# A change to a kernel

A Trainium2 kernel in raw Bass. Each change is traced through the code before it is run; then its result is given, and at the end why.

## The inputs

From the reference program:

~~~python
kernel_name = 'mk_gnn_preln_d4_gnn_r32_1c4498'
~~~

The reference program's inputs, by name, type and shape:

~~~text
x: float32 [3125, 256]
src: int32 [53125]
dst: int32 [53125]
edge_type_64: int32 [53125]
edge_weight: float32 [53125]
L0_gnn_weight: float32 [256, 256]
L0_gnn_attn_l: float32 [4, 64]
L0_gnn_attn_r: float32 [4, 64]
L1_gnn_W1: float32 [256, 256]
L1_gnn_b1: float32 [256]
L1_gnn_W2: float32 [256, 256]
L1_gnn_b2: float32 [256]
L2_gnn_query_emb: float32 [256]
L2_gnn_Wq: float32 [256, 256]
L2_gnn_bq: float32 [256]
L2_gnn_Wk: float32 [256, 256]
L2_gnn_bk: float32 [256]
L2_gnn_Wv: float32 [256, 256]
L2_gnn_bv: float32 [256]
L2_gnn_rel_w: float32 [64, 64]
L2_gnn_Wo: float32 [256, 256]
L2_gnn_bo: float32 [256]
L2_gnn_gamma: float32 [256]
L2_gnn_beta: float32 [256]
L3_gnn_W1: float32 [4, 256, 256]
L3_gnn_b1: float32 [4, 256]
L3_gnn_W2: float32 [4, 256, 64]
L3_gnn_b2: float32 [4, 64]
L3_gnn_A1: float32 [4, 129, 129]
L3_gnn_ab1: float32 [4, 129]
L3_gnn_A2: float32 [4, 129, 1]
L3_gnn_ab2: float32 [4, 1]
~~~

## The kernel

This version passes the check below. Parts that the changes do not touch are left out, as marked.

~~~python
from contextlib import ExitStack
import concourse.bass as bass
from concourse import mybir
ALU = mybir.AluOpType
ACT = mybir.ActivationFunctionType
AX = mybir.AxisListType
F32 = mybir.dt.float32
BF16 = mybir.dt.bfloat16
I32 = mybir.dt.int32
N = 3125
D = 256
E = 53125
H = 4
HD = 64
NB = 25
NR = 125
REL = 64
ATT = 2 * HD + 1
HA = H * ATT
EC = 416
ELAST = E - 127 * EC
NKEY = NB + 1
UT = 2
NU = (E + NB * (128 * UT - 1)) // (128 * UT)
RING = 4
AHEAD = 3
NT = UT * (NU + 1 + AHEAD)
NIT = NU // RING
# ... lines 29 to 36 left out
        self.eng, self.sem, self.n, self.i, self.per, self.inner = eng, sem, 0, None, 0, 0
# ... lines 38 to 46 left out
        self.i, self.per, self.inner = i, per, 0
# ... lines 48 to 50 left out
class Phase:
# ... lines 52 to 56 left out
    def sb(self, name, shape, dt=F32):
        return self.ctx.enter_context(self.nc.sbuf_tensor(f"{self.name}_{name}", shape, dt))
    def psum(self, name, shape, dt=F32):
        return self.ctx.enter_context(self.nc.psum_tensor(f"{self.name}_{name}", shape, dt))
    def sem(self, name):
        self.sems.append(self.nc.alloc_semaphore(f"{self.name}_{name}"))
        return self.sems[-1]
# ... lines 64 to 69 left out
def at(i, k, c):
    return i * k + c
# ... lines 72 to 92 left out
def wait_for(eng, sem, value):
    if not isinstance(value, int) or value > 0:
        eng.wait_ge(sem, value)
def stage_indices(act, index, slots, got, staged):
    def body(i):
        for k in range(RING):
            wait_for(act, got[k], at(i, 16 * UT, 0))
            act.copy(slots[:, k, :], index[:, bass.ds((i * RING + k) * UT, UT)]).then_inc(staged, 1)
    each_round(act, NIT, body)
def in_slots(i, k, ahead):
    return i * RING + (k + ahead), (k + ahead) % RING
def stage_ahead(act, index, slots, got, staged, i, k, ahead=AHEAD):
# ... lines 105 to 115 stand in the diff
                                        bass.IndirectOffsetOnAxis(ap=slots[:, k, j:j + 1], axis=0)).then_inc(got[k], 16)
    each_round(pool, NIT, body)
def turned_tile(ps, j):
    return tile_slot(ps, j)[:, 0:2 * NR].rearrange("p (k n) -> p k n", k=2)
def turn_and_multiply(pe, slots, ident, ps_turned, turned_slots, weights, ps_product, sems):
    filled, turned, turned_taken, multiplied, product_taken = sems
    nw = len(weights)
    for s in (turned, turned_taken):
        pe.sem_inc(s, TG)
    for s in (multiplied, product_taken):
        pe.sem_inc(s, TG * nw)
    with pe.Fori(0, NB // TG) as g:
# ... lines 128 to 134 left out
        for j in range(TG):
            pe.wait_ge(turned_taken, at(g, TG, TG + j + 1))
            for m in range(nw):
# ... lines 138 to 142 left out
                last.then_inc(multiplied, 1)
def feed_products(dve, fill, take, slots, ps_turned, turned_slots, ps_product, sems, nw=1):
    filled, turned, turned_taken, multiplied, product_taken = sems
    with dve.Fori(0, NB // TG) as g:
        for j in range(TG):
            dve.wait_ge(turned, at(g, TG, j + 1))
            fill(g * TG + j, slots[:, j, :]).then_inc(filled, 1)
        for j in range(TG):
            dve.wait_ge(turned, at(g, TG, TG + j + 1))
            dve.wait_ge(multiplied, at(g, TG * nw, (j + 1) * nw))
            dve.tensor_copy(turned_slots[:, j, :, :], turned_tile(ps_turned, j)).then_inc(turned_taken, 1)
        for p in range(TG * nw):
            dve.wait_ge(multiplied, at(g, TG * nw, TG * nw + p + 1))
            take(g * TG + p // nw, p % nw, tile_slot(ps_product, p)[0:NR, :]).then_inc(product_taken, 1)
# ... lines 157 to 166 stand in the diff
    rec_dst = nc.dram_tensor("rec_dst", (128 * NT, RW), F32).ap()
    top = ExitStack()
    with top:
        c = {}
        c["x"] = top.enter_context(nc.sbuf_tensor("x_nodes", [NR, NB, D], F32))
        c["iota"] = top.enter_context(nc.sbuf_tensor("iota", [128, 256], F32))
        c["row"] = top.enter_context(nc.sbuf_tensor("row", [128, 1], F32))
        c["ident"] = top.enter_context(nc.sbuf_tensor("ident", [128, 128], F32))
        c["bucket"] = top.enter_context(nc.sbuf_tensor("bucket", [128, 2, NU + AHEAD], I32))
        sort_edges_and_layer_0(nc, t, c, rec_src, rec_dst)
        c["record"] = top.enter_context(nc.sbuf_tensor("edge_records", [128, 2, NT, RW], F32))
# ... lines 178 to 186 left out
def sort_edges_and_layer_0(nc, t, c, rec_src, rec_dst):
    with Phase(nc, "sort") as phase:
        sb, sem = phase.sb, phase.sem
        iota, row, ident, bucket = c["iota"], c["row"], c["ident"], c["bucket"]
# ... lines 191 to 194 left out
        before = sb("before", [128, 128])
# ... lines 196 to 198 left out
        count = arena[:, NKEY * EC:2 * NKEY * EC].rearrange("p (b e) -> p b e", b=NKEY)
# ... lines 200 to 228 left out
        ps = phase.psum("ps_counts", [128, 512], F32)
# ... lines 230 to 234 left out
        dstep = sem("dstep")
# ... lines 236 to 244 left out
        turned = sem("turned")
        turned_taken = sem("turned_taken")
        multiplied = sem("multiplied")
# ... lines 248 to 253 left out
        staged = sem("staged")
# ... lines 255 to 452 left out
def layer_1(nc, t, c, rec_src, rec_dst):
    tab_h = nc.dram_tensor("tab_h", (N, D), F32).ap()
    x, iota, ident = c["x"], c["iota"], c["ident"]
    with Phase(nc, "l1") as phase:
        sb, sem = phase.sb, phase.sem
        h = sb("h", [NR, NB, D])
        square = sb("square", [NR, NB, D])
        acc = sb("acc", [NR, NB, D + 1])
# ... lines 461 to 464 left out
        slots = sb("slots", [NR, TG, D])
        turned_slots = sb("turned_slots", [128, TG, 2, NR])
        idx_slot = sb("idx_slot", [128, RING, UT], I32)
        rows = sb("rows", [128, RING, UT, D + 1])
        sel = sb("sel", [128, RING, UT, 128])
        ps = phase.psum("ps", [128, 8, 512], F32)
        ps_turned, ps_product, ps_sum = ps[:, 0:4], ps[:, 4:7], ps[:, 0:4]
        records_loaded, w_loaded, w_turned, w_ready = sem("records_loaded"), sem("w_loaded"), sem("w_turned"), sem("w_ready")
        dstep, var_ready, std_ready, h_ready, h_stored = (sem(n) for n in ("dstep", "var_ready", "std_ready", "h_ready", "h_stored"))
        others_ready = sem("others_ready")
        dense = [[sem(f"{n}{k}") for n in ("filled", "turned", "turned_taken", "multiplied", "product_taken")] for k in range(2)]
        staged, apart, sel_ready, summed, added = (sem(n) for n in ("staged", "apart", "sel_ready", "summed", "added"))
        got = [sem(f"got{k}") for k in range(RING)]
# ... lines 478 to 509 left out
            def body(i):
                for k in range(RING):
                    pe.wait_ge(sel_ready, at(i, RING, k + 1))
                    wait_for(pe, added, at(i, RING, k + 1 - RING))
                    pe.wait_ge(got[k], at(i, 16 * UT, 16 * UT))
                    for j in range(UT):
                        last = pe.matmul(ps_sum[0:NR, k, 0:D + 1], sel[:, k, j, 0:NR], rows[:, k, j, :],
                                         start=(j == 0), stop=(j == UT - 1))
                    last.then_inc(summed, 1)
# ... lines 519 to 522 left out
        def _(dve):
# ... lines 524 to 532 left out
            dve.sem_inc(h_ready, 1)
# ... lines 534 to 538 left out
            step(dve.tensor_tensor(x[:], x[:], bias[:, 0, :].unsqueeze(1).to_broadcast([NR, NB, D]), ALU.add))
            feed_products(dve, lambda b, slot: dve.tensor_copy(slot, h[:, b, :]), add_to_x, slots, ps_turned, turned_slots, ps_product, dense[0])
            def body(i):
                for k in range(RING):
                    wait_for(dve, summed, at(i, RING, k + 1 - RING))
# ... lines 544 to 551 stand in the diff
            step(dve.tensor_scalar(total, acc[:, :, D], 1.0, None, ALU.max))
            step(dve.reciprocal(total, total))
            step(dve.tensor_tensor(acc[:, :, 0:D], acc[:, :, 0:D], wide(total), ALU.mult))
            feed_products(dve, lambda b, slot: dve.tensor_copy(slot, acc[:, b, 0:D]), add_to_x, slots, ps_turned, turned_slots, ps_product, dense[1])
def layer_2(nc, t, c):
    with Phase(nc, "l2") as phase:
        sb = phase.sb
# ... lines 559 to 561 left out
        b["score"] = sb("score", [128, NT, H])
        b["top"] = sb("top", [NR, NB, H])
# ... lines 564 to 568 left out
def layer_2_scores(nc, t, c, b):
    x, iota, ident = c["x"], c["iota"], c["ident"]
    record, bucket = c["record"][:, 1], c["bucket"][:, 1]
    with Phase(nc, "l2a") as phase:
        sb, sem = phase.sb, phase.sem
        h, v, score = b["h"], b["v"], b["score"]
# ... lines 575 to 579 left out
        rel = sb("rel", [REL, HD])
        rel_wide = sb("rel_wide", [REL, H, HD])
        slots = sb("slots", [NR, TG, D])
        turned_slots = sb("turned_slots", [128, TG, 2, NR])
        idx_slot = sb("idx_slot", [128, RING, UT], I32)
# ... lines 585 to 591 stand in the diff
        nodes_ready, k_stored, others_ready = sem("nodes_ready"), sem("k_stored"), sem("others_ready")
# ... lines 593 to 599 stand in the diff
        def _(sp):
            for k, name in enumerate("qkv"):
                sp.dma_start(w[:, k], t[f"L2_gnn_W{name}"].rearrange("(k p) d -> p k d", p=128)).then_inc(w_loaded, 16)
# ... lines 603 to 609 left out
        def _(pool):
            pool.wait_ge(k_stored, 32)
            gather_rows(pool, b["tab_k"], idx_slot, lambda k, j: rows[:, k, j, :], got, staged, apart, keys_ready)
        @block.scalar
        def _(act):
            act.wait_ge(var_ready, 1)
            act.activation(stats[:, 2, :], stats[:, 1, :], ACT.Sqrt).then_inc(std_ready, 1)
# ... lines 617 to 631 stand in the diff
            pe.wait_ge(w_loaded, 128)
            turn_and_multiply(pe, slots, ident, ps_turned, turned_slots, [w[:, k] for k in range(3)], ps_product, dense)
            pe.wait_ge(nodes_ready, 1)
            def turn(i, k, ahead):
                u, slot = in_slots(i, k, ahead)
                pe.wait_ge(sel_ready, at(i, RING, k + ahead + 1))
                wait_for(pe, sel_turned_ready, at(i, RING, k + ahead - 1))
                for j in range(UT):
                    for half in range(2):
                        last = pe.transpose(ps[:, slot % 2, (2 * j + half) * 128:(2 * j + half + 1) * 128],
# ... lines 642 to 665 stand in the diff
            step = Steps(dve, dstep)
            dve.memset(sel[:], 0.0)
            step(dve.memset(score[:], 0.0))
# ... lines 669 to 677 left out
            feed_products(dve, lambda n, slot: dve.tensor_tensor(slot, h[:, n, :], bias[:, 3, :], ALU.add),
                          lambda n, m, product: dve.tensor_tensor(nodes[m][:, n, :], product, bias[:, m, :], ALU.add),
                          slots, ps_turned, turned_slots, ps_product, dense, nw=3)
            dve.sem_inc(nodes_ready, 1)
            def select(i, k, ahead):
                u, slot = in_slots(i, k, ahead)
                wait_for(dve, sel_turned_ps, at(i, RING, k + ahead + 1 - RING))
                for j in range(UT):
                    tile = u * UT + j
# ... lines 687 to 705 stand in the diff
    record, bucket = c["record"][:, 1], c["bucket"][:, 1]
    parts = 3 * UT * H
    with Phase(nc, "l2b") as phase:
        sb, sem = phase.sb, phase.sem
# ... lines 710 to 716 left out
        barred = sb("barred", [128, 2, UT, 128], BF16)
        piece_rows = sb("piece_rows", [parts, 2, 128], BF16)
        unit_top = sb("unit_top", [NR, 2, H])
# ... lines 720 to 727 stand in the diff
            def body(i):
                for k in range(RING):
                    act.wait_ge(turned, at(i, RING, k + 1))
                    wait_for(act, laid, at(i, RING, k - 1))
                    act.activation(barred[:, k % 2], ps_turned[:, k % 2, 0:UT * 128].rearrange("p (j n) -> p j n", j=UT),
                                   ACT.Identity, bias=negative[:, 0:1], scale=BIG)
                    act.copy(piece_rows[:, k % 2], ps_turned[0:parts, k % 2, UT * 128:(UT + 1) * 128]).then_inc(rows_ready, 1)
            each_round(act, NIT, body)
        @block.tensor
        def _(pe):
            def turn(i, k, ahead):
                u, slot = in_slots(i, k, ahead)
                pe.wait_ge(sel_ready, at(i, RING, k + ahead + 1))
                wait_for(pe, rows_ready, at(i, RING, k + ahead - 1))
                for j in range(UT):
                    pe.transpose(ps_turned[:, slot % 2, j * 128:(j + 1) * 128], sel[:, slot, j, :], ident_b[:])
                pe.transpose(ps_turned[0:parts, slot % 2, UT * 128:(UT + 1) * 128], piece_slot[:, slot, :], ident_b[:]).then_inc(turned, 1)
            def body(i):
# ... lines 746 to 752 stand in the diff
                                  start=True, stop=False)
                        for hd in range(H):
                            last = pe.matmul(bank[:, hd * 128:(hd + 1) * 128], pick[:, j * H + hd, :], piece_rows[:, k % 2],
                                             start=False, stop=(hd == H - 1))
                    last.then_inc(laid, 1)
            turn(0, 0, 0)
            each_round(pe, NIT, body)
        @block.vector
        def _(dve):
# ... lines 762 to 777 left out
            def select(i, k, ahead):
                u, slot = in_slots(i, k, ahead)
                wait_for(dve, turned, at(i, RING, k + ahead + 1 - RING))
                dve.tensor_copy(piece_slot[:, slot, :], pieces[:, bass.ds(u, 1)].rearrange("p o n k -> p (o n k)"))
# ... lines 782 to 801 stand in the diff
    record, bucket = c["record"][:, 1], c["bucket"][:, 1]
    with Phase(nc, "l2c") as phase:
        sb, sem = phase.sb, phase.sem
        h, v, score, top = b["h"], b["v"], b["score"], b["top"]
        acc = sb("acc", [NR, NB, D + H])
# ... lines 807 to 810 left out
        slots = sb("slots", [NR, TG, D])
        turned_slots = sb("turned_slots", [128, TG, 2, NR])
        idx_slot = sb("idx_slot", [128, RING, UT], I32)
        rows = sb("rows", [128, RING, UT, D])
        sel = sb("sel", [128, RING, UT, 128])
        sel_turned = sb("sel_turned", [128, 2, UT, 128])
        shifted = sb("shifted", [128, 2, UT, H])
        weighted = sb("weighted", [128, RING, UT, D + H])
        ps = phase.psum("ps", [128, 8, 512], F32)
        ps_turned, ps_product = ps[:, 0:4], ps[:, 4:7]
        w_loaded, dstep, var_ready, std_ready = (sem(n) for n in ("w_loaded", "dstep", "var_ready", "std_ready"))
        dense = [sem(n) for n in ("filled", "turned", "turned_taken", "multiplied", "product_taken")]
        staged, apart, sel_ready, sel_turned_ps, sel_turned_ready = (
            sem(n) for n in ("staged", "apart", "sel_ready", "sel_turned_ps", "sel_turned_ready"))
        top_rows, shifted_ready, exp_ready, weighted_ready, summed, added = (
            sem(n) for n in ("top_rows", "shifted_ready", "exp_ready", "weighted_ready", "summed", "added"))
        got = [sem(f"got{k}") for k in range(RING)]
# ... lines 828 to 837 left out
        def _(act):
            def take(i, k, ahead):
                u, slot = in_slots(i, k, ahead)
                act.wait_ge(sel_turned_ps, at(i, RING, k + ahead + 1))
                wait_for(act, top_rows, at(i, RING, k + ahead - 1))
                act.copy(sel_turned[:, slot % 2], ps[:, slot % 2, 0:UT * 128].rearrange("p (j n) -> p j n", j=UT)).then_inc(sel_turned_ready, 1)
            def exponentials(i, k, ahead):
                u, slot = in_slots(i, k, ahead)
                act.wait_ge(shifted_ready, at(i, RING, k + ahead + 1))
                wait_for(act, summed, at(i, RING, k + ahead + 1 - RING))
                act.activation(weighted[:, slot, :, D:D + H], shifted[:, slot % 2], ACT.Exp, scale=1.0 / HD ** 0.5).then_inc(exp_ready, 1)
# ... lines 849 to 860 stand in the diff
            act.activation(stats[:, 2, :], stats[:, 1, :], ACT.Sqrt).then_inc(std_ready, 1)
        @block.tensor
        def _(pe):
            def turn(i, k, ahead):
                u, slot = in_slots(i, k, ahead)
                pe.wait_ge(sel_ready, at(i, RING, k + ahead + 1))
                wait_for(pe, sel_turned_ready, at(i, RING, k + ahead - 1))
# ... lines 868 to 899 stand in the diff
        def _(dve):
            step = Steps(dve, dstep)
            step(dve.memset(acc[:], 0.0))
            def select(i, k, ahead):
                u, slot = in_slots(i, k, ahead)
                wait_for(dve, summed, at(i, RING, k + ahead + 1 - RING))
                for j in range(UT):
                    last = select_nodes(dve, sel[:, slot, j, :], iota, record, u * UT + j)
                last.then_inc(sel_ready, 1)
            def shift(i, k, ahead):
                u, slot = in_slots(i, k, ahead)
                dve.wait_ge(top_rows, at(i, RING, k + ahead + 1))
                wait_for(dve, exp_ready, at(i, RING, k + ahead - 1))
                dve.tensor_tensor(shifted[:, slot % 2], score[:, bass.ds(u * UT, UT), :],
                                  ps[:, 2 + slot % 2, 0:UT * H].rearrange("p (j h) -> p j h", j=UT), ALU.subtract).then_inc(shifted_ready, 1)
            def weigh(i, k):
                dve.wait_ge(exp_ready, at(i, RING, k + 1))
                wait_for(dve, summed, at(i, RING, k + 1 - RING))
                dve.wait_ge(got[k], at(i, 16 * UT, 16 * UT))
                for j in range(UT):
                    last = dve.tensor_tensor(weighted[:, k, j, 0:D].rearrange("p (h d) -> p h d", h=H),
                                             rows[:, k, j, :].rearrange("p (h d) -> p h d", h=H),
# ... lines 922 to 938 stand in the diff
            step(dve.tensor_tensor(total, total, empty[:], ALU.add))
            step(dve.reciprocal(total, total))
            for n in range(NB):
                rest = v[:, n, :].rearrange("p (h d) -> p h d", h=H)
                sums = acc[:, n, 0:D].rearrange("p (h d) -> p h d", h=H)
                dve.tensor_tensor(rest, rest, empty[:, n, :].unsqueeze(2).to_broadcast([NR, H, HD]), ALU.mult)
# ... lines 945 to 959 left out
def layer_3(nc, t, c):
    with ExitStack() as ctx:
        b = {}
        b["tab_dst"] = nc.dram_tensor("tab_dst", (N, HA), F32).ap()
        b["tab_feats"] = nc.dram_tensor("tab_feats", (N, D), F32).ap()
        b["score"] = ctx.enter_context(nc.sbuf_tensor("l3_score", [128, NT, H], F32))
        with nc.sbuf_tensor("l3_hid_src", [NR + 1, NB, HA], F32) as hid_src:
# ... lines 967 to 970 left out
def layer_3_nodes(nc, t, c, b):
    x, ident = c["x"], c["ident"]
    hid_src = b["hid_src"]
    with Phase(nc, "l3a") as phase:
        sb, sem = phase.sb, phase.sem
# ... lines 976 to 983 left out
        slots = sb("slots", [NR, TG, D])
# ... lines 985 to 989 left out
        ps = phase.psum("ps", [128, 8, 512], F32)
        PARTS = ((0, 3), (3, 5))
        w_loaded, dstep, var_ready, std_ready = (sem(n) for n in ("w_loaded", "dstep", "var_ready", "std_ready"))
        bias_turned, bias_ready = sem("bias_turned"), sem("bias_ready")
        filled, turned, turned_taken, hidden_ps, hidden_ready, feats_ps, feats_ready, node_ps, node_taken = (
            sem(n) for n in ("filled", "turned", "turned_taken", "hidden_ps", "hidden_ready", "feats_ps", "feats_ready",
                             "node_ps", "node_taken"))
        rows_ready, rows_stored, edge_row_loaded = sem("rows_ready"), sem("rows_stored"), sem("edge_row_loaded")
# ... lines 998 to 1033 left out
            def body(g):
                for hd in range(H):
                    act.wait_ge(hidden_ps, at(g, H, hd + 1))
                    wait_for(act, feats_ps, at(g, H, hd))
                    for m in range(2):
                        for s, (lo, hi) in enumerate(PARTS):
                            last = act.activation(hidden[:, m, lo:hi, :], ps[:, 2 * m + s, 0:(hi - lo) * NR].rearrange("p (j n) -> p j n", n=NR),
                                                  ACT.Relu, bias=b1[:, hd, m:m + 1])
                    last.then_inc(hidden_ready, 1)
                    take_feats(g, hd)
# ... lines 1044 to 1089 left out
        def _(dve):
# ... lines 1091 to 1101 left out
            def body(g):
# ... lines 1103 to 1123 left out
                dve.sem_inc(rows_ready, 1)
            each_round(dve, groups, body)
def layer_3_scores(nc, t, c, b):
    iota, ident = c["iota"], c["ident"]
    record, bucket = c["record"][:, 0], c["bucket"][:, 0]
    with Phase(nc, "l3b") as phase:
        sb, sem = phase.sb, phase.sem
        score, hid_src = b["score"], b["hid_src"]
        a2 = sb("a2", [128, HA])
        idx_slot = sb("idx_slot", [128, RING, UT], I32)
        rows = sb("rows", [128, RING, UT, HA])
        sel = sb("sel", [128, RING, UT, 128])
        sel_turned = sb("sel_turned", [128, 2, UT, 128])
        hid = sb("hid", [128, 2, UT, HA])
        dots = sb("dots", [128, 2, UT, H])
        ps = phase.psum("ps", [128, 6, 512], F32)
# ... lines 1140 to 1146 stand in the diff
        def _(sp):
# ... lines 1148 to 1154 stand in the diff
                u, slot = in_slots(i, k, ahead)
                act.wait_ge(sel_turned_ps, at(i, RING, k + ahead + 1))
                wait_for(act, src_ps, at(i, RING * UT, (k + ahead - 1) * UT))
                act.copy(sel_turned[:, slot % 2], ps[:, slot % 2, 0:UT * 128].rearrange("p (j n) -> p j n", j=UT)).then_inc(sel_turned_ready, 1)
            def body(i):
# ... lines 1160 to 1166 stand in the diff
                stage_ahead(act, c["other"][:, 0], idx_slot, got, staged, 0, u, 0)
            take(0, 0, 0)
            each_round(act, NIT, body)
        @block.tensor
        def _(pe):
            def turn(i, k, ahead):
                u, slot = in_slots(i, k, ahead)
                pe.wait_ge(sel_ready, at(i, RING, k + ahead + 1))
                wait_for(pe, sel_turned_ready, at(i, RING, k + ahead - 1))
                for j in range(UT):
# ... lines 1177 to 1191 stand in the diff
            turn(0, 0, 1)
            each_round(pe, NIT, body)
        @block.vector
        def _(dve):
            dve.memset(sel[:], 0.0)
            dve.memset(score[:], 0.0).then_inc(dstep, 1)
            dve.wait_ge(dstep, 1)
            dve.wait_ge(a2_loaded, 16)
            def select(i, k, ahead):
                u, slot = in_slots(i, k, ahead)
                wait_for(dve, sel_turned_ps, at(i, RING, k + ahead + 1 - RING))
                for j in range(UT):
                    select_nodes(dve, sel[:, slot, j, 0:NR], iota, record, u * UT + j)
                dve.tensor_copy(sel[:, slot, :, NR], record[:, bass.ds(u * UT, UT), 2]).then_inc(sel_ready, 1)
            def dot(i, k):
                slot = k % 2
                dve.wait_ge(relu_ready, at(i, RING, k + 1))
                for j in range(UT):
                    for hd in range(H):
# ... lines 1211 to 1238 stand in the diff
    record, bucket = c["record"][:, 0], c["bucket"][:, 0]
    with Phase(nc, "l3c") as phase:
        sb, sem = phase.sb, phase.sem
        score = b["score"]
        acc = sb("acc", [NR, NB, D + H])
        bias = sb("bias", [128, H])
        barred = sb("barred", [128, NT])
        top = sb("top", [128, 2, H])
        idx_slot = sb("idx_slot", [128, RING, UT], I32)
        rows = sb("rows", [128, RING, UT, D])
        sel = sb("sel", [128, RING, UT, 128])
        weighted = sb("weighted", [128, RING, UT, D + H])
        ps = phase.psum("ps", [128, RING, 512], F32)
        bias_loaded, dstep, top_ready, tops_ready, shifted_ready, exp_ready = (
            sem(n) for n in ("bias_loaded", "dstep", "top_ready", "tops_ready", "shifted_ready", "exp_ready"))
        staged, apart, sel_ready, weights_ready, weighted_ready, summed, added = (
            sem(n) for n in ("staged", "apart", "sel_ready", "weights_ready", "weighted_ready", "summed", "added"))
        got = [sem(f"got{k}") for k in range(RING)]
# ... lines 1257 to 1272 left out
            def body(i):
                for k in range(RING):
                    wait_for(act, summed, at(i, RING, k + 1 - RING))
                    act.copy(weighted[:, k, :, D:D + H], score[:, bass.ds((i * RING + k) * UT, UT), :]).then_inc(weights_ready, 1)
                    stage_ahead(act, c["other"][:, 0], idx_slot, got, staged, i, k)
# ... lines 1278 to 1280 left out
            def body(i):
                for k in range(RING):
                    pe.wait_ge(sel_ready, at(i, RING, k + 1))
                    pe.wait_ge(weighted_ready, at(i, RING, k + 1))
                    pe.wait_ge(weights_ready, at(i, RING, k + 1))
                    wait_for(pe, added, at(i, RING, k + 1 - RING))
                    for j in range(UT):
                        last = pe.matmul(ps[0:NR, k, 0:D + H], sel[:, k, j, 0:NR], weighted[:, k, j, :],
                                         start=(j == 0), stop=(j == UT - 1))
                    last.then_inc(summed, 1)
            each_round(pe, NIT, body)
        @block.vector
        def _(dve):
# ... lines 1294 to 1300 left out
            dve.tensor_reduce(top[:, 0, :], score[:].rearrange("p t h -> p h t"), AX.X, ALU.max).then_inc(top_ready, 1)
            dve.wait_ge(tops_ready, 1)
            dve.tensor_tensor(score[:], score[:], top[:, 1, :].unsqueeze(1).to_broadcast([128, NT, H]), ALU.subtract).then_inc(shifted_ready, 1)
            dve.wait_ge(exp_ready, 1)
            def select(i, k, ahead):
                u, slot = in_slots(i, k, ahead)
                wait_for(dve, summed, at(i, RING, k + ahead + 1 - RING))
                for j in range(UT):
# ... lines 1309 to 1314 stand in the diff
                    dve.wait_ge(got[k], at(i, 16 * UT, 16 * UT))
                    for j in range(UT):
                        last = dve.tensor_tensor(weighted[:, k, j, 0:D].rearrange("p (h d) -> p h d", h=H),
                                                 rows[:, k, j, :].rearrange("p (h d) -> p h d", h=H),
                                                 score[:, bass.ds((i * RING + k) * UT + j, 1), :].rearrange("p o h -> p (o h)")
# ... lines 1320 to 1330 stand in the diff
            step(dve.reciprocal(total, total))
            for n in range(NB):
                sums = acc[:, n, 0:D].rearrange("p (h d) -> p h d", h=H)
                last = dve.tensor_tensor(sums, sums, total[:, n, :].unsqueeze(2).to_broadcast([NR, H, HD]), ALU.mult)
# ... lines 1335 to 1355 left out
~~~

## The check

Each version is built for the chip and then run in the instruction-level simulator with its race detector on. The run must end, and the outputs must be finite and agree with the reference within bounds. A version can fail by a data race, a semaphore race, a deadlock, NaN or inf, wrong values, a read of memory that it has not written, or a refusal by the build. The simulator fills memory that was never written with NaN and refuses most reads of bytes that still belong to an earlier tile. The race detector takes semaphore waits and drains, with what follows from them, as order. Queue order serves between TensorE's matmuls and transposes, except in the row-tile case below; on another engine it does not order a compute instruction's write after an earlier compute instruction's read, whatever the distance. It also counts as data races, when nothing orders them, two engines on one PSUM bank and 32-partition quadrant, reads included; two matmuls from different row tiles of one tiling mode into one bank and quadrant; and two Pool instructions in which different Q7 cores both read or both write the same 16 partitions, the cores being counted from each operand's start partition. A wait on an engine's compute instruction covers its earlier compute instructions. Most reads of SBUF or PSUM bytes last written under another tensor's name are refused, padding included.

## Change 1, to the kernel above

~~~diff
--- before.py
+++ after.py
@@ -105,11 +105,11 @@
     u, slot = in_slots(i, k, ahead)
     wait_for(act, got[slot], at(i, 16 * UT, (k + ahead) // RING * 16 * UT))
     act.copy(slots[:, slot, :], index[:, bass.ds(u * UT, UT)]).then_inc(staged, 1)
-def gather_rows(pool, table, slots, rows, got, staged, apart, freed):
+def gather_rows(pool, table, slots, rows, got, staged, apart, freed, per=1):
     def body(i):
         for k in range(RING):
             pool.wait_ge(staged, at(i, RING, k + 1))
-            wait_for(pool, freed, at(i, RING, k + 1 - RING))
+            wait_for(pool, freed, at(i, RING * per, (k + 1 - RING) * per))
             pool.sem_inc(apart, 1)
             for j in range(UT):
                 pool.indirect_dma_start(rows(k, j), None, table,
@@ -157,10 +157,16 @@
     dve.wait_ge(product_taken, (NB + TG) * nw)
 def select_nodes(dve, out, iota, record, tile):
     return dve.tensor_scalar(out, iota[:, 0:out.shape[1]], record[:, bass.ds(tile, 1), 1], None, ALU.is_equal)
-def add_unit(dve, i, k, acc, sums, bucket, summed, added):
+def load_buckets(nc, engine, bucket, first, count=RING):
+    return nc.values_load_multi_w_load_instructions(bucket[0:1, bass.ds(first, count)], engines=(engine,),
+                                                    min_val=0, max_val=NB - 1)[1]
+def load_buckets_before(nc, engine, bucket, i):
+    if isinstance(i, int) and i == 0:
+        return (None,) + tuple(load_buckets(nc, engine, bucket, 0, RING - 1))
+    return load_buckets(nc, engine, bucket, i * RING - 1)
+def add_unit(dve, i, k, acc, sums, b, summed, added):
     dve.wait_ge(summed, at(i, RING, k + 1))
     wait_for(dve, added, at(i, RING, k))
-    b = dve.value_load(bucket[0:1, bass.ds(i * RING + k, 1)], min_val=0, max_val=NB - 1)
     dve.tensor_tensor(acc[:, bass.ds(b, 1), :], acc[:, bass.ds(b, 1), :], sums.unsqueeze(1), ALU.add).then_inc(added, 1)
 def make_program(nc, t, out, upto=4):
     rec_src = nc.dram_tensor("rec_src", (128 * NT, RW), F32).ap()
@@ -544,8 +550,9 @@
                     for j in range(UT):
                         last = select_nodes(dve, sel[:, k, j, 0:NR], iota, c["record"][:, 0], (i * RING + k) * UT + j)
                     last.then_inc(sel_ready, 1)
-                for k in range(RING):
-                    add_unit(dve, i, k, acc, ps_sum[0:NR, k, 0:D + 1], c["bucket"][:, 0], summed, added)
+                buckets = load_buckets(nc, mybir.EngineType.DVE, c["bucket"][:, 0], i * RING)
+                for k in range(RING):
+                    add_unit(dve, i, k, acc, ps_sum[0:NR, k, 0:D + 1], buckets[k], summed, added)
             each_round(dve, NIT, body)
             dve.wait_ge(added, NU)
             total = stats[:, 0, :]
@@ -585,7 +592,7 @@
         rows = sb("rows", [128, RING, UT, D])
         sel = sb("sel", [128, RING, UT, 256])
         sel_turned = sb("sel_turned", [128, 2, UT, 256])
-        q_rows = sb("q_rows", [128, 2, UT, D])
+        keys = sb("keys", [128, 2, UT, D])
         ps = phase.psum("ps", [128, 8, 512], F32)
         ps_turned, ps_product = ps[:, 0:4], ps[:, 4:7]
         w_loaded, dstep, var_ready, std_ready = (sem(n) for n in ("w_loaded", "dstep", "var_ready", "std_ready"))
@@ -593,7 +600,7 @@
         dense = [sem(n) for n in ("filled", "turned", "turned_taken", "multiplied", "product_taken")]
         staged, apart, sel_ready, sel_turned_ps, sel_turned_ready = (
             sem(n) for n in ("staged", "apart", "sel_ready", "sel_turned_ps", "sel_turned_ready"))
-        keys_ready, q_ready, multiplied, scored = (sem(n) for n in ("keys_ready", "q_ready", "e_multiplied", "scored"))
+        rows_ps, keys_ready, products_ready, scored = (sem(n) for n in ("rows_ps", "keys_ready", "products_ready", "scored"))
         got = [sem(f"got{k}") for k in range(RING)]
         block = phase.ctx.enter_context(nc.Block())
         @block.sync
@@ -617,15 +624,16 @@
             act.wait_ge(others_ready, 1)
             for u in range(AHEAD):
                 stage_ahead(act, c["other"][:, 1], idx_slot, got, staged, 0, u, 0)
+            def take(i, k, ahead):
+                u, slot = in_slots(i, k, ahead)
+                act.wait_ge(sel_turned_ps, at(i, RING, k + ahead + 1))
+                wait_for(act, rows_ps, at(i, RING, k + ahead - 1))
+                act.copy(sel_turned[:, slot % 2], ps[:, slot % 2].rearrange("p (j n) -> p j n", j=UT)).then_inc(sel_turned_ready, 1)
             def body(i):
                 for k in range(RING):
                     stage_ahead(act, c["other"][:, 1], idx_slot, got, staged, i, k)
-                    act.wait_ge(sel_turned_ps, at(i, RING, k + 1))
-                    wait_for(act, multiplied, at(i, RING, k - 1))
-                    act.copy(sel_turned[:, k % 2], ps[:, k % 2].rearrange("p (j n) -> p j n", j=UT)).then_inc(sel_turned_ready, 1)
-                    act.wait_ge(multiplied, at(i, RING, k + 1))
-                    wait_for(act, scored, at(i, RING, k - 1))
-                    act.copy(q_rows[:, k % 2], ps[:, 2 + k % 2].rearrange("p (j d) -> p j d", j=UT)).then_inc(q_ready, 1)
+                    take(i, k, 1)
+            take(0, 0, 0)
             each_round(act, NIT, body)
         @block.tensor
         def _(pe):
@@ -642,24 +650,20 @@
                                             sel[:, slot, j, half * 128:(half + 1) * 128], ident[:])
                 last.then_inc(sel_turned_ps, 1)
             def body(i):
-                for k in range(RING):
-                    turn(i, k, 1)
-                    wait_for(pe, scored, at(i, RING, k - 1))
-                    pe.wait_ge(got[k], at(i, 16 * UT, 16 * UT))
+                buckets = load_buckets(nc, mybir.EngineType.PE, bucket, i * RING)
+                for k in range(RING):
+                    turn(i, k, 2)
                     pe.wait_ge(sel_turned_ready, at(i, RING, k + 1))
+                    wait_for(pe, products_ready, at(i, RING, k - 1))
                     for j in range(UT):
-                        keys = ps[:, 4 + k % 2, j * D:(j + 1) * D]
-                        pe.matmul(keys, ident[:], rows[:, k, j, :], start=True, stop=False)
-                        last = pe.matmul(keys, sel_turned[0:REL, k % 2, j, 128:256],
-                                         rel_wide[:].rearrange("r h d -> r (h d)"), start=False, stop=True)
-                    last.then_inc(keys_ready, 1)
-                    wait_for(pe, q_ready, at(i, RING, k - 1))
-                    node_tile = pe.value_load(bucket[0:1, bass.ds(i * RING + k, 1)], min_val=0, max_val=NB - 1)
+                        pe.matmul(ps[:, 4 + k % 2, j * D:(j + 1) * D], sel_turned[0:REL, k % 2, j, 128:256],
+                                  rel_wide[:].rearrange("r h d -> r (h d)"), start=True, stop=True)
                     for j in range(UT):
                         last = pe.matmul(ps[:, 2 + k % 2, j * D:(j + 1) * D], sel_turned[0:NR, k % 2, j, 0:128],
-                                         q[:, bass.ds(node_tile, 1), :].rearrange("p o d -> p (o d)"), start=True, stop=True)
-                    last.then_inc(multiplied, 1)
+                                         q[:, bass.ds(buckets[k], 1), :].rearrange("p o d -> p (o d)"), start=True, stop=True)
+                    last.then_inc(rows_ps, 1)
             turn(0, 0, 0)
+            turn(0, 0, 1)
             each_round(pe, NIT, body)
         @block.vector
         def _(dve):
@@ -687,19 +691,27 @@
                     dve.tensor_scalar(sel[:, slot, j, 0:NR], iota[:, 0:NR], record[:, bass.ds(tile, 1), 1], None, ALU.is_equal)
                     last = dve.tensor_scalar(sel[:, slot, j, 128:128 + REL], iota[:, 0:REL], record[:, bass.ds(tile, 1), 2], None, ALU.is_equal)
                 last.then_inc(sel_ready, 1)
-            def body(i):
-                for k in range(RING):
-                    select(i, k, 2)
+            def reduce(i, k):
+                dve.wait_ge(products_ready, at(i, RING, k + 1))
+                dve.tensor_reduce(score[:, bass.ds((i * RING + k) * UT, UT), :],
+                                  keys[:, k % 2].rearrange("p j (h d) -> p (j h) d", h=H), AX.X, ALU.add).then_inc(scored, 1)
+            def body(i):
+                for k in range(RING):
+                    dve.wait_ge(rows_ps, at(i, RING, k + 1))
+                    dve.wait_ge(got[k], at(i, 16 * UT, 16 * UT))
+                    wait_for(dve, scored, at(i, RING, k - 1))
+                    dve.tensor_tensor(keys[:, k % 2], rows[:, k], ps[:, 4 + k % 2].rearrange("p (j d) -> p j d", j=UT),
+                                      ALU.add).then_inc(keys_ready, 1)
+                    if k or not isinstance(i, int):
+                        reduce(i, k - 1)
                     dve.wait_ge(keys_ready, at(i, RING, k + 1))
-                    dve.wait_ge(q_ready, at(i, RING, k + 1))
-                    keys = ps[:, 4 + k % 2].rearrange("p (j d) -> p j d", j=UT)
-                    dve.tensor_tensor(q_rows[:, k % 2], q_rows[:, k % 2], keys, ALU.mult).then_inc(dstep, 1)
-                    dve.wait_ge(dstep, at(i, RING, step.n + k + 1))
-                    dve.tensor_reduce(score[:, bass.ds((i * RING + k) * UT, UT), :],
-                                      q_rows[:, k % 2].rearrange("p j (h d) -> p (j h) d", h=H), AX.X, ALU.add).then_inc(scored, 1)
-            select(0, 0, 0)
-            select(0, 1, 0)
+                    dve.tensor_tensor(keys[:, k % 2], keys[:, k % 2], ps[:, 2 + k % 2].rearrange("p (j d) -> p j d", j=UT),
+                                      ALU.mult).then_inc(products_ready, 1)
+                    select(i, k, 3)
+            for u in range(3):
+                select(0, 0, u)
             each_round(dve, NIT, body)
+            reduce(NIT, -1)
             dve.wait_ge(scored, NU)
 def layer_2_top(nc, c, b):
     iota, row, ident, score, top = c["iota"], c["row"], c["ident"], b["score"], b["top"]
@@ -720,8 +732,8 @@
         negative = sb("negative", [128, 1])
         ps = phase.psum("ps", [128, 4, 512], F32)
         ps_turned = phase.psum("ps_turned", [128, 2, 1024], BF16)
-        dstep, sel_ready, turned, rows_ready, laid, topped = (
-            sem(n) for n in ("dstep", "sel_ready", "turned", "rows_ready", "laid", "topped"))
+        dstep, sel_ready, turned, rows_ready, laid, reduced, topped = (
+            sem(n) for n in ("dstep", "sel_ready", "turned", "rows_ready", "laid", "reduced", "topped"))
         block = phase.ctx.enter_context(nc.Block())
         @block.scalar
         def _(act):
@@ -746,7 +758,7 @@
                 for k in range(RING):
                     turn(i, k, 1)
                     pe.wait_ge(rows_ready, at(i, RING, k + 1))
-                    wait_for(pe, topped, at(i, RING, k - 1))
+                    wait_for(pe, reduced, at(i, RING, k - 1))
                     for j in range(UT):
                         bank = ps[:, 2 * (k % 2) + j]
                         pe.matmul(bank, ident_b[:], barred[:, k % 2, j, :].unsqueeze(1).to_broadcast([128, H, 128]),
@@ -782,20 +794,25 @@
                 for j in range(UT):
                     last = select_nodes(dve, sel[:, slot, j, :], iota, record, u * UT + j)
                 last.then_inc(sel_ready, 1)
-            def body(i):
-                for k in range(RING):
-                    select(i, k, 2)
+            def merge(i, k, n):
+                dve.wait_ge(reduced, at(i, RING, k + 1))
+                wait_for(dve, topped, at(i, RING, k))
+                dve.tensor_tensor(top[:, bass.ds(n, 1), :], top[:, bass.ds(n, 1), :], unit_top[:, k % 2, :].unsqueeze(1),
+                                  ALU.max).then_inc(topped, 1)
+            def body(i):
+                buckets = load_buckets_before(nc, mybir.EngineType.DVE, bucket, i)
+                for k in range(RING):
                     dve.wait_ge(laid, at(i, RING, k + 1))
                     dve.tensor_reduce(unit_top[:, k % 2, :], ps[0:NR, 2 * (k % 2):2 * (k % 2) + 2, :].rearrange(
-                        "p j (h e) -> p h j e", h=H), AX.XY, ALU.max).then_inc(dstep, 1)
-                    dve.wait_ge(dstep, at(i, RING, step.n + k + 1))
-                    wait_for(dve, topped, at(i, RING, k))
-                    n = dve.value_load(bucket[0:1, bass.ds(i * RING + k, 1)], min_val=0, max_val=NB - 1)
-                    dve.tensor_tensor(top[:, bass.ds(n, 1), :], top[:, bass.ds(n, 1), :], unit_top[:, k % 2, :].unsqueeze(1),
-                                      ALU.max).then_inc(topped, 1)
-            select(0, 0, 0)
-            select(0, 1, 0)
+                        "p j (h e) -> p h j e", h=H), AX.XY, ALU.max).then_inc(reduced, 1)
+                    if k or not isinstance(i, int):
+                        merge(i, k - 1, buckets[k])
+                    select(i, k, 3)
+            for u in range(3):
+                select(0, 0, u)
             each_round(dve, NIT, body)
+            last_bucket, = load_buckets(nc, mybir.EngineType.DVE, bucket, NU - 1, 1)
+            merge(NIT, -1, last_bucket)
             dve.wait_ge(topped, NU)
 def layer_2_values(nc, t, c, b):
     x, iota, ident = c["x"], c["iota"], c["ident"]
@@ -849,12 +866,12 @@
             def body(i):
                 for k in range(RING):
                     stage_ahead(act, c["other"][:, 1], idx_slot, got, staged, i, k)
-                    take(i, k, 2)
                     exponentials(i, k, 1)
+                    take(i, k, 3)
             for u in range(AHEAD):
                 stage_ahead(act, c["other"][:, 1], idx_slot, got, staged, 0, u, 0)
-            take(0, 0, 0)
-            take(0, 0, 1)
+            for u in range(3):
+                take(0, 0, u)
             exponentials(0, 0, 0)
             each_round(act, NIT, body)
             act.wait_ge(var_ready, 1)
@@ -868,32 +885,35 @@
                 for j in range(UT):
                     last = pe.transpose(ps[:, slot % 2, j * 128:(j + 1) * 128], sel[:, slot, j, :], ident[:])
                 last.then_inc(sel_turned_ps, 1)
-            def tops(i, k, ahead):
+            def tops(i, k, ahead, n):
                 u, slot = in_slots(i, k, ahead)
                 pe.wait_ge(sel_turned_ready, at(i, RING, k + ahead + 1))
                 wait_for(pe, shifted_ready, at(i, RING, k + ahead - 1))
-                n = pe.value_load(bucket[0:1, bass.ds(u, 1)], min_val=0, max_val=NB - 1)
                 for j in range(UT):
                     last = pe.matmul(ps[:, 2 + slot % 2, j * H:(j + 1) * H], sel_turned[0:NR, slot % 2, j, :],
                                      top[:, bass.ds(n, 1), :].rearrange("p o h -> p (o h)"), start=True, stop=True)
                 last.then_inc(top_rows, 1)
             def body(i):
-                for k in range(RING):
-                    turn(i, k, 2)
-                    tops(i, k, 1)
+                buckets = load_buckets(nc, mybir.EngineType.PE, bucket, i * RING + 2)
+                for k in range(RING):
+                    tops(i, k, 2, buckets[k])
                     pe.wait_ge(weighted_ready, at(i, RING, k + 1))
                     wait_for(pe, added, at(i, RING, k + 1 - RING))
                     for j in range(UT):
                         last = pe.matmul(ps[0:NR, 4 + k, 0:D + H], sel[:, k, j, 0:NR], weighted[:, k, j, :],
                                          start=(j == 0), stop=(j == UT - 1))
                     last.then_inc(summed, 1)
+                    turn(i, k, 3)
+            first_buckets = load_buckets(nc, mybir.EngineType.PE, bucket, 0, 2)
             turn(0, 0, 0)
             turn(0, 0, 1)
-            tops(0, 0, 0)
+            tops(0, 0, 0, first_buckets[0])
+            turn(0, 0, 2)
+            tops(0, 0, 1, first_buckets[1])
             each_round(pe, NIT, body)
             pe.wait_ge(w_loaded, 64)
             pe.wait_ge(added, NU)
-            pe.wait_ge(sel_turned_ready, NU + 2)
+            pe.wait_ge(sel_turned_ready, NU + 3)
             pe.wait_ge(shifted_ready, NU + 1)
             turn_and_multiply(pe, slots, ident, ps_turned, turned_slots, [wo], ps_product, dense)
         @block.vector
@@ -922,17 +942,19 @@
                                              weighted[:, k, j, D:D + H].unsqueeze(2).to_broadcast([128, H, HD]), ALU.mult)
                 last.then_inc(weighted_ready, 1)
             def body(i):
-                for k in range(RING):
+                buckets = load_buckets_before(nc, mybir.EngineType.DVE, bucket, i)
+                for k in range(RING):
+                    weigh(i, k)
+                    shift(i, k, 1)
+                    if k or not isinstance(i, int):
+                        add_unit(dve, i, k - 1, acc, ps[0:NR, 4 + (k - 1) % RING, 0:D + H], buckets[k], summed, added)
                     select(i, k, 3)
-                    shift(i, k, 1)
-                    weigh(i, k)
-                    if k or not isinstance(i, int):
-                        add_unit(dve, i, k - 1, acc, ps[0:NR, 4 + (k - 1) % RING, 0:D + H], bucket, summed, added)
             for u in range(3):
                 select(0, 0, u)
             shift(0, 0, 0)
             each_round(dve, NIT, body)
-            add_unit(dve, NIT, -1, acc, ps[0:NR, 4 + RING - 1, 0:D + H], bucket, summed, added)
+            last_bucket, = load_buckets(nc, mybir.EngineType.DVE, bucket, NU - 1, 1)
+            add_unit(dve, NIT, -1, acc, ps[0:NR, 4 + RING - 1, 0:D + H], last_bucket, summed, added)
             dve.wait_ge(added, NU)
             total = acc[:, :, D:D + H]
             step(dve.tensor_scalar(empty[:], total, 0.0, None, ALU.is_equal))
@@ -1140,7 +1162,7 @@
         a2_loaded, dstep, staged, apart, sel_ready, sel_turned_ps, sel_turned_ready = (
             sem(n) for n in ("a2_loaded", "dstep", "staged", "apart", "sel_ready", "sel_turned_ps", "sel_turned_ready"))
         src_ps, hid_ready, relu_ready, scored = (sem(n) for n in ("src_ps", "hid_ready", "relu_ready", "scored"))
-        hid_units = sem("hid_units")
+        dotted = sem("dotted")
         got = [sem(f"got{k}") for k in range(RING)]
         block = phase.ctx.enter_context(nc.Block())
         @block.sync
@@ -1148,7 +1170,7 @@
             sp.dma_start(a2[:], bcast_rows(t["L3_gnn_A2"].rearrange("h a o -> (h a o)"), 128)).then_inc(a2_loaded, 16)
         @block.gpsimd
         def _(pool):
-            gather_rows(pool, b["tab_dst"], idx_slot, lambda k, j: rows[:, k, j, :], got, staged, apart, hid_units)
+            gather_rows(pool, b["tab_dst"], idx_slot, lambda k, j: rows[:, k, j, :], got, staged, apart, hid_ready, per=UT)
         @block.scalar
         def _(act):
             def take(i, k, ahead):
@@ -1160,7 +1182,7 @@
                 for k in range(RING):
                     stage_ahead(act, c["other"][:, 0], idx_slot, got, staged, i, k)
                     take(i, k, 1)
-                    act.wait_ge(hid_units, at(i, RING, k + 1))
+                    act.wait_ge(hid_ready, at(i, RING * UT, (k + 1) * UT))
                     flat = hid[:, k % 2].rearrange("p j a -> p (j a)")
                     act.activation(flat, flat, ACT.Relu).then_inc(relu_ready, 1)
             for u in range(AHEAD):
@@ -1177,15 +1199,15 @@
                     last = pe.transpose(ps[:, slot % 2, j * 128:(j + 1) * 128], sel[:, slot, j, :], ident[:])
                 last.then_inc(sel_turned_ps, 1)
             def body(i):
+                buckets = load_buckets(nc, mybir.EngineType.PE, bucket, i * RING)
                 for k in range(RING):
                     turn(i, k, 2)
                     pe.wait_ge(sel_turned_ready, at(i, RING, k + 1))
-                    n = pe.value_load(bucket[0:1, bass.ds(i * RING + k, 1)], min_val=0, max_val=NB - 1)
                     for j in range(UT):
                         wait_for(pe, hid_ready, at(i, RING * UT, (k - 1) * UT + j + 1))
                         for half in range(2):
                             last = pe.matmul(ps[:, 2 + 2 * j + half, 0:HA // 2], sel_turned[0:NR + 1, k % 2, j, :],
-                                             hid_src[:, bass.ds(n, 1), half * (HA // 2):(half + 1) * (HA // 2)].rearrange("p o a -> p (o a)"),
+                                             hid_src[:, bass.ds(buckets[k], 1), half * (HA // 2):(half + 1) * (HA // 2)].rearrange("p o a -> p (o a)"),
                                              start=True, stop=True)
                         last.then_inc(src_ps, 1)
             turn(0, 0, 0)
@@ -1211,28 +1233,32 @@
                         cols = slice(hd * ATT, (hd + 1) * ATT)
                         last = dve.tensor_tensor_reduce(hid[:, slot, j, cols], hid[:, slot, j, cols], a2[:, cols], 1.0, 0.0,
                                                         ALU.mult, ALU.add, dots[:, slot, j, hd:hd + 1])
-                last.then_inc(dstep, 1)
-                dve.wait_ge(dstep, at(i, RING, k + 2))
-                dve.tensor_copy(score[:, bass.ds((i * RING + k) * UT, UT), :], dots[:, slot]).then_inc(scored, 1)
-            def body(i):
-                for k in range(RING):
-                    select(i, k, 3)
+                last.then_inc(dotted, 1)
+            def keep(i, k):
+                dve.wait_ge(dotted, at(i, RING, k + 1))
+                dve.tensor_copy(score[:, bass.ds((i * RING + k) * UT, UT), :], dots[:, k % 2]).then_inc(scored, 1)
+            def body(i):
+                for k in range(RING):
                     dve.wait_ge(got[k], at(i, 16 * UT, 16 * UT))
-                    wait_for(dve, scored, at(i, RING, k - 1))
+                    wait_for(dve, dotted, at(i, RING, k - 1))
                     for j in range(UT):
                         dve.wait_ge(src_ps, at(i, RING * UT, k * UT + j + 1))
                         last = dve.tensor_tensor(hid[:, k % 2, j, :].rearrange("p (s a) -> p s a", s=2),
                                                  rows[:, k, j, :].rearrange("p (s a) -> p s a", s=2),
                                                  ps[:, 2 + 2 * j:4 + 2 * j, 0:HA // 2], ALU.add)
                         last.then_inc(hid_ready, 1)
-                    dve.wait_ge(hid_ready, at(i, RING * UT, (k + 1) * UT))
-                    dve.sem_inc(hid_units, 1)
+                    select(i, k, 3)
+                    if k > 1 or not isinstance(i, int):
+                        keep(i, k - 2)
                     if k or not isinstance(i, int):
+                        wait_for(dve, scored, at(i, RING, k - 2))
                         dot(i, k - 1)
             for u in range(3):
                 select(0, 0, u)
             each_round(dve, NIT, body)
+            keep(NIT, -2)
             dot(NIT, -1)
+            keep(NIT, -1)
             dve.wait_ge(scored, NU)
 def layer_3_pool(nc, t, c, b):
     x, iota = c["x"], c["iota"]
@@ -1309,6 +1335,7 @@
                     last = select_nodes(dve, sel[:, slot, j, 0:NR], iota, record, u * UT + j)
                 last.then_inc(sel_ready, 1)
             def body(i):
+                buckets = load_buckets_before(nc, mybir.EngineType.DVE, bucket, i)
                 for k in range(RING):
                     select(i, k, 2)
                     wait_for(dve, summed, at(i, RING, k + 1 - RING))
@@ -1320,11 +1347,12 @@
                                                  .unsqueeze(2).to_broadcast([128, H, HD]), ALU.mult)
                     last.then_inc(weighted_ready, 1)
                     if k or not isinstance(i, int):
-                        add_unit(dve, i, k - 1, acc, ps[0:NR, (k - 1) % RING, 0:D + H], bucket, summed, added)
+                        add_unit(dve, i, k - 1, acc, ps[0:NR, (k - 1) % RING, 0:D + H], buckets[k], summed, added)
             select(0, 0, 0)
             select(0, 0, 1)
             each_round(dve, NIT, body)
-            add_unit(dve, NIT, -1, acc, ps[0:NR, RING - 1, 0:D + H], bucket, summed, added)
+            last_bucket, = load_buckets(nc, mybir.EngineType.DVE, bucket, NU - 1, 1)
+            add_unit(dve, NIT, -1, acc, ps[0:NR, RING - 1, 0:D + H], last_bucket, summed, added)
             dve.wait_ge(added, NU)
             total = acc[:, :, D:D + H]
             step(dve.tensor_scalar(total, total, 1e-10, None, ALU.add))
~~~

### Trace

1. The diff, in order.
   - `gather_rows`: a `per` factor on `freed`.
   - `add_unit`: takes a ready bucket value. New `load_buckets` and `load_buckets_before`.
   - l1: four buckets per round for `add_unit`.
   - l2a: `q_rows` becomes `keys`. The identity matmul goes and DVE adds `rows`. `take` moves ahead by 1, `turn` by 2, `select` by 3. Semaphores `rows_ps` and `products_ready`; PSUM banks 0-5.
   - l2b: new `reduced`; `merge` is deferred by one unit; `select` ahead by 3. `unit_top` has 2 slots.
   - l2c: reorders `take`, `turn`, `tops`, `select`. The bucket window starts at `i * RING + 2`.
   - l3b: `hid_units` and the `dstep` wait go; `dotted` and `keep` arrive; `dots` has 2 slots.
   - l3c: bucket loads only.

2. Sizes. NU = (53125 + 25*255)//256 = 59500//256 = 232, NIT = 58, `bucket` holds 235 columns, NT = 472. The l2c window at i = 57 reads columns 230..233, inside 235. `select` ahead by 3 reaches unit 234, tiles 468 and 469, inside 472. `load_buckets_before` at i = 1 loads columns 3..6, so `buckets[k]` is unit 4i+k-1. At i = 0 it is (None, 0, 1, 2), and k = 0 is skipped by `if k or ...`. Who writes bucket column 233 is in lines left out.

3. l1: `buckets[k]` is unit 4i+k, and `added` still chains each sum into `acc`. The mapping holds.

4. l2a, PSUM. PE at unit k runs `wait_for(pe, products_ready, ...k - 1)` before banks 4+k%2 and 2+k%2. The last readers are the add and multiply of unit k-2. The multiply gives count k-1, and the add is earlier on DVE and so covered. `turn(i, k, 2)` reuses bank k%2 after `sel_turned_ready` k+1, the ACT copy of unit k. `take` of unit k+1 writes `sel_turned` after `rows_ps` k, the last read of unit k-1. Each reuse has its wait. The add and the multiply each take one PSUM input, which is legal for VectorE.

5. l2a, `keys` slots. Could the add of unit k overwrite `keys[:, k % 2]` while `reduce` of k-2 reads it? `wait_for(dve, scored, at(i, RING, k - 1))` stands before the add. For k = 2 it needs 1, supplied by `reduce(0)` in trip 1. The multiply waits `keys_ready` k+1 and the reduce waits `products_ready`. The last, `reduce(NIT, -1)`, waits 232 and reads slot 1 for unit 231. `rows[:, k]` is freed by `keys_ready`, whose instruction is now the reader itself. Closed.

6. l2a, progress. At PE unit k, `turn` needs `sel_ready` k+3. Three selects precede the loop and one follows each unit, so k+3 exist. `select(i, k, 3)` waits `sel_turned_ps` k, the transpose of the slot's former unit. ACT's `take` of k+1 needs `sel_turned_ps` k+2, already given by the turn in trip k-1. No cycle.

7. l2b, `unit_top`. DVE now runs in trip k: `wait_ge(laid, k+1)`; `tensor_reduce(unit_top[:, k % 2, :], ...)` incrementing `reduced`; `merge(i, k - 1, ...)`, waiting `reduced` k and `topped` k-1 and reading `unit_top[:, (k-1) % 2]`; `select(i, k, 3)`.
   - Trip 0: the reduce writes slot 0, `reduced` = 1; no merge; select unit 3.
   - Trip 1: the reduce writes slot 1; `merge(0)` waits `reduced` 1, reads slot 0 and increments `topped` to 1; select unit 4 waits `turned` 1.
   - Trip 2: after `laid` 3, the reduce writes slot 0. `merge(1)`, which waits `topped` 1, comes only afterwards.

   Does anything order the slot 0 write of trip 2 after the slot 0 read of `merge(0)`? No `topped` wait stands between them on DVE; the waits are `turned` 1 and `laid` 3.

8. Could `laid` 3 carry the order through PE? PE at unit 2 runs `turn(0, 2, 1)`, needing `sel_ready` 4. That is the select of unit 3, issued in trip 0, before `merge(0)`. It then waits `rows_ready` 3, from ACT, which waits `turned` 3 and `laid` 1. `turned` 3 rests on `sel_ready` 3, older still. `wait_for(pe, reduced, at(i, RING, k - 1))` needs 1, the reduce of trip 0, also before `merge(0)`. No path includes `topped` 1 or any DVE instruction issued after `merge(0)`.

   The middle trips repeat it: `laid` k+1 implies `sel_ready` k+2, given in trip k-2, while `merge(k-2)` is in trip k-1. The removed order had `wait_for(dve, topped, at(i, RING, k))` of unit k-1 ahead of the reduce of unit k, which covered `merge(k-2)`. Only DVE queue order is left for this write after read, and the check does not accept it. The Trainium skill's VectorE page likewise says that its DRAIN is a start-to-start gap and not a data-visibility fence. This is a data race.

9. l2b otherwise: the PSUM pair 2*(k%2) is read only by the reduce, and `reduced` k-1 releases it. `piece_slot` and `sel` wait `turned` k before reuse. `top` is chained by `topped`.

10. l2c. PE trip k: `tops` of k+2 needs `sel_turned_ready` k+3 and `shifted_ready` k+1. ACT has three takes ahead plus k. DVE shifts unit k in trip k-1. `take(i, k, 3)` waits `top_rows` k+2, met by the `tops` of trip k-1, and `sel_turned_ps` k+4 from the `turn` that closes trip k. `select(i, k, 3)` waits `summed` k. Total takes are 3 + 232 = 235, matching `NU + 3`. It proceeds.

11. l3b, `dots`. In the loop, `wait_for(dve, scored, at(i, RING, k - 2))` precedes `dot(i, k - 1)`, covering `keep` of k-3. The tail is `keep(NIT, -2)`, `dot(NIT, -1)`, `keep(NIT, -1)`. `dot` of unit 231 writes slot 1, last read by `keep` of 229 (`scored` 230) in trip 231. The tail waits `dotted` 231 and `relu_ready` 232. The `hid_ready` 464 behind the latter was given earlier in trip 231 than that keep, but `dotted` 231 is the dot of unit 230, issued after `keep(229)`. A wait on it covers the earlier keep, so this tail closes.

12. By the same test, l2b has nothing like it: `merge` of k-1 waits `reduced` k, from an instruction before `merge(k-2)`, and it comes after the dangerous write. l3b's `per=UT` gives `freed` = 2(k-3), matching two `hid_ready` increments per unit. The l3c bucket mapping follows step 2.

13. Weighing. The `unit_top` reuse in l2b is unordered on every schedule from unit 2 on, and nothing earlier was found to fail. The race detector should report the reduce's write against the merge's read; values would probably be right in timing. The forecast is a data race.

Verdict before the run: it fails with a data race (chance of passing: 4 in 100).

### Result

The version failed with a data race.

~~~text
RaceCondition: Single-core race (core 0)
WRITE(l2b_unit_top) without proper synchronization with prior op READ(l2b_unit_top) which is DVE instruction #2874, but this WRITE is only synchronized with DVE instructions through #2872.
Prior Instruction I-3430 : DVE TensorTensor out=[dt.float32@l2_top_set:R[DVE_tmp_3435][[100, 125], [1, 4]]] in=[dt.float32@l2_top_set:R[DVE_tmp_3435][[100, 125], [1, 4]], dt.float32@l2b_unit_top_set:[[8, 125], [1, 4]]] op=AluOpType.max  update:S[l2b_topped]++1
Current Instruction I-3442 : DVE TensorReduce wait:S[l2b_laid]>=3 out=[dt.float32@l2b_unit_top_set:[[8, 125], [1, 4]]] in=[dt.float32@l2b_ps_set:[[2048, 125], [128, 4], [512, 2], [1, 128]]] op=AluOpType.max axis=AxisListType.XY  update:S[l2b_reduced]++1
~~~

## Trying a fix

Steps 7 and 8 found this fault: `l2b_laid` >= 3 marks the unit 2 reduce writing slot 0 of `unit_top`, and DVE #2874, incrementing `l2b_topped`, is `merge(0)`. Order reaches only #2872. The reduce needs `topped` k-1 first.

~~~diff
--- before.py
+++ after.py
@@ -804,4 +804,5 @@
                 for k in range(RING):
                     dve.wait_ge(laid, at(i, RING, k + 1))
+                    wait_for(dve, topped, at(i, RING, k - 1))
                     dve.tensor_reduce(unit_top[:, k % 2, :], ps[0:NR, 2 * (k % 2):2 * (k % 2) + 2, :].rearrange(
                         "p j (h e) -> p h j e", h=H), AX.XY, ALU.max).then_inc(reduced, 1)
~~~

At unit k the count k-1 on `topped` is reached by `merge` of k-2, issued in the trip before, so the slot's last read is ordered and no cycle arises. `merge(i, k - 1, ...)` already waits for the same count. The two-slot reuses in l2a and l3b have such waits. The remaining risk is a fault in l2c, l3b or l3c that this one hid, such as the look-ahead read of bucket column 233, whose writer is left out. Chance of passing: 87 in 100.

The patched version passed the check.

The pass confirms that the one added wait orders the reuse of `unit_top`, and that neither l2c, l3b nor l3c hid a fault the check reports, the read of bucket column 233 included; the patched version was not run on a chip. The patch cures the fault with no more order than needed. It makes the reduce wait only until the merge two units back has completed; the deferral stays.

## Why change 1 failed

The rule that decides the case is the stated check's: on VectorE, queue order does not order a write after an earlier read. Before the change, the `topped` wait inside unit k-1 stood ahead of the reduce of unit k and covered the merge of unit k-2. Deferring the merge moved that wait behind the write.

On a chip, likely only the checker objects. The Trainium skill's TensorE page calls the VectorE queue strict FIFO, and its VectorE page measures stale data for read-after-write, which one intervening op removed. Here the hazard is write-after-read, with unit 4's select in between. No chip run is shown.

The trace in hindsight. The forecast of the trace was right, and steps 7 and 8 decided it.

The pass of the patched version, which differs by one wait, settles the closings of steps 4 to 6 and 9 to 12 for the simulator, including the `dots` tail. Step 2 left the writer of `bucket` column 233 to omitted lines; the pass settles that for the simulator too.

To carry over. When a consumer is deferred by one unit behind a two-slot buffer, and it shares an engine other than TensorE with the producer, check that a wait or a drain before the producer's next write to the slot covers the consumer's read from two units back. Trace what each remaining cross-engine wait rests on, since it may predate that read.
